# A change to a kernel

A Trainium2 kernel in raw Bass. Each change is traced through the code before it is run; then its result is given, and at the end why.

## The inputs

From the reference program:

~~~python
kernel_name = 'mk_macaron_d1_jaxref_r8_7b21a2'
_drawn_inputs = setup_inputs
def setup_inputs(seed: int=0):
    np.random.seed(seed)
    _w = jnp.asarray
    def _L0_attn_setup():
        import jax, jax.numpy as jnp
        import numpy as np
        HIDDEN = 256
        N_HEADS = 16
        N_KV_HEADS = 4
        HEAD_DIM = 128
        THETA = 10000.0
        MASK_NEG = -2.3819763e+38
        def apply_rotary_emb(x, theta=THETA):
            B, S, H, D = x.shape
            half = D // 2
            freqs = 1.0 / theta ** (jnp.arange(0, D, 2, dtype=jnp.float32) / D)
            ang = jnp.arange(S, dtype=jnp.float32)[:, None] * freqs[None, :]
            cos = jnp.cos(ang)[None, :, None, :]
            sin = jnp.sin(ang)[None, :, None, :]
            xf = x.astype(jnp.float32)
            x1, x2 = (xf[..., :half], xf[..., half:])
            real = x1 * cos - x2 * sin
            imag = x1 * sin + x2 * cos
            return jnp.concatenate([real, imag], axis=-1).astype(x.dtype)
        key = jax.random.key(seed)
        k1, k2, k3 = jax.random.split(key, 3)
        B, S = (2, 256)
        lim_qkv = 1.0 / np.sqrt(HIDDEN)
        lim_o = 1.0 / np.sqrt(N_HEADS * HEAD_DIM)
        x = jax.random.normal(k1, (B, S, HIDDEN), dtype=jnp.float32)
        Wqkv = jax.random.uniform(k2, (HIDDEN, (N_HEADS + 2 * N_KV_HEADS) * HEAD_DIM), minval=-lim_qkv, maxval=lim_qkv, dtype=jnp.float32)
        Wo = jax.random.uniform(k3, (N_HEADS * HEAD_DIM, HIDDEN), minval=-lim_o, maxval=lim_o, dtype=jnp.float32)
        return {'x': x, 'Wqkv': Wqkv, 'Wo': Wo}
    _L0_attn_in = _L0_attn_setup()
    def _L0_ffn_setup():
        import jax, jax.numpy as jnp
        import numpy as np
        B, T, D, F, E, K = (2, 128, 256, 96, 16, 2)
        key = jax.random.key(seed)
        k0, k1, k2, k3, k4 = jax.random.split(key, 5)
        scale = 0.02
        return {'x': jax.random.normal(k0, (B, T, D), dtype=jnp.float32), 'router_w': jax.random.normal(k1, (D, E), dtype=jnp.float32) * scale, 'gate_w': jax.random.normal(k2, (E, D, F), dtype=jnp.float32) * scale, 'up_w': jax.random.normal(k3, (E, D, F), dtype=jnp.float32) * scale, 'down_w': jax.random.normal(k4, (E, F, D), dtype=jnp.float32) * scale}
    _L0_ffn_in = _L0_ffn_setup()
    _d = {'L0_attn_x': _L0_attn_in['x'], 'L0_attn_Wqkv': _L0_attn_in['Wqkv'], 'L0_attn_Wo': _L0_attn_in['Wo'], 'L0_ffn_router_w': _L0_ffn_in['router_w'], 'L0_ffn_gate_w': _L0_ffn_in['gate_w'], 'L0_ffn_up_w': _L0_ffn_in['up_w'], 'L0_ffn_down_w': _L0_ffn_in['down_w']}
    _x0 = _d['L0_attn_x']
    _d['L0_attn_x'] = jax.random.normal(jax.random.fold_in(jax.random.key(seed), 1), (4, 512, 256), dtype=_x0.dtype)
    del _x0
    return _d
def setup_inputs(seed=0):
    import zlib
    import numpy as np
    out = dict(_drawn_inputs(seed))
    spreads = {}
    factors = {'L0_ffn_router_w': 8.0,
     'L0_ffn_gate_w': 7.789,
     'L0_ffn_up_w': 7.719,
     'L0_ffn_down_w': 7.69}
    for name, (base, spread) in spreads.items():
        noise = np.random.default_rng([zlib.crc32(name.encode()), seed]).standard_normal(out[name].shape)
        drawn = base * np.exp(spread * noise) if base else spread * noise
        out[name] = jnp.asarray(drawn.astype(out[name].dtype))
    for name, factor in factors.items():
        out[name] = (out[name] * factor).astype(out[name].dtype)
    return out
~~~

## The kernel

This version passes the check below. Parts that the changes do not touch are left out, as marked.

~~~python
from contextlib import ExitStack
import concourse.bass as bass
import numpy as np
from concourse import mybir
F32 = mybir.dt.float32
F32R = mybir.dt.float32r
BF16 = mybir.dt.bfloat16
I32 = mybir.dt.int32
U32 = mybir.dt.uint32
ALU = mybir.AluOpType
ACT = mybir.ActivationFunctionType
AX_X = mybir.AxisListType.X
P = 128
# ... lines 14 to 21 stand in the diff
        self.pairs = 2 * self.nt * P
# ... lines 23 to 29 stand in the diff
        self.E, _, self.F = gate
        self.T = self.S // P
        self.K = self.D // P
        self.H = wo[0] // P
        self.KV = (wqkv[1] // P - self.H) // 2
        self.G = self.H // self.KV
        self.N = self.B * self.T
        self.GU = 2 * self.K * self.F
        self.UQ = self.KV * 3
        self.UO = self.H // 2
        self.UA = self.UQ + self.UO
# ... lines 41 to 43 left out
def program(nc, A, z, ctx):
    B, S, D, E, F, T, K, G, KV, N = z.B, z.S, z.D, z.E, z.F, z.T, z.K, z.G, z.KV, z.N
    pools = []
# ... lines 47 to 55 stand in the diff
        return ctx.enter_context(nc.semaphore(name))
    with ExitStack() as own:
        wF_raw = sb("wF_raw", [P, 40, 512], F32, own)
        wA_raw = sb("wA_raw", [P, 40, 512], F32, own)
    with ExitStack() as own:
        wF_mask = sb("wF_mask", [P, 40, 1024], BF16, own)
    def routing(at, name):
        nt = MT if name == "C" else N
# ... lines 64 to 82 left out
    RW = D + 1
    with ExitStack() as own:
# ... lines 85 to 87 left out
        rowC = sb("rowC", [P, MT, RW], F32, own)
        C.update(placing(own, "C"))
    wF = sb("wF", [P, 40, 512], F32R)
    wA = sb("wA", [P, 40, 512], F32R)
    x = sb("x", [P, B, T, D], F32)
    xf = sb("xf", [P, K, S], F32)
    work = sb("work", [P, T * D], F32)
    ident = sb("ident", [P, P], F32)
# ... lines 96 to 101 stand in the diff
    mv = sb("mv", [P, 5, T], F32)
# ... lines 103 to 109 stand in the diff
        O.update(placing(own, "O"))
    prob1 = sb("prob1", [P, G, S], F32)
    prob0 = sb("prob0", [P, G, S - P], F32)
# ... lines 113 to 117 left out
    ssum = sb("ssum", [P, 2, G], F32)
    rinv = sb("rinv", [P, 4, G], F32)
    ps = ctx.enter_context(nc.psum_tensor("ps", [P, 8, 512], F32))
# ... lines 121 to 127 stand in the diff
    x_in = [sem(f"x_in{b}") for b in range(B)]
    w_hi = sem("w_hi")
    w_lo = sem("w_lo")
# ... lines 131 to 153 left out
    tab_done = sem("tab_done")
    weight_done = sem("weight_done")
    first_in = [sem(f"first_in{r}") for r in range(FR)]
# ... lines 157 to 163 stand in the diff
    h_done = sem("h_done")
    ht_ps = sem("ht_ps")
    ht_done = sem("ht_done")
    y_ps = sem("y_ps")
    y_evac = sem("y_evac")
    y_out = [sem(f"y_out{r}") for r in range(RING)]
    acc_in = [sem(f"acc_in{t}") for t in range(N)]
    gat_in = [sem(f"gat_in{r}") for r in range(GR)]
# ... lines 172 to 182 left out
    q_lo = sem("q_lo")
# ... lines 184 to 195 left out
    UB = KV * T
    PB = KV * T * (T + 1) // 2
    SBANK, TBANK, OBANK, WBANK, JBANK = 0, 3, 5, 6, 7
# ... lines 199 to 209 left out
    KCOL, VCOL, VALUES = G, G + 1, G + 2
# ... lines 211 to 253 left out
    def group_order(engine, g, table=None, first=False):
        out, due = [], carried.get((engine, g - 1), [])
        for item in (table or ORDER)[engine].split():
# ... lines 257 to 259 left out
            due = [(wait - 1, w) for wait, w in due]
            if what == "recip":
                out += [("ln", k, step) for step in (LN_FIRST if first else LN_AT).get(k, ())]
            if g == LN_GROUP and what in ("J", "Ja", "Jd") and n == VALUES:
                due = [(after, (what, k, -1 - kk)) for kk, after in enumerate(AX_AFTER[what])]
            out += [w for wait, w in due if wait == 0]
            due = [(wait, w) for wait, w in due if wait > 0]
        carried[engine, g] = due
        return out
    AX_AFTER = {"J": (3, 7), "Ja": (2, 5), "Jd": (2, 6)}
# ... lines 270 to 276 left out
    def task_count(k, col):
        more, k = divmod(k, UB)
# ... lines 279 to 295 left out
    AHEAD = 2
# ... lines 297 to 303 left out
        return G + 3 + JN * (B - 1) + sum(n >= 0 and k < g * T for k, n in order)
    PT_SLOT, A_SLOT, ODD, EVEN, XH = 0, 8, 12, 24, 36
# ... lines 306 to 318 stand in the diff
        return wF[:, PT_SLOT + 2 * (n % 4) + part]
    def a_at(k, part):
        return wF[:, A_SLOT + 2 * (k % 2) + part]
    def xh_at(kk):
        return wF[:, XH + kk]
    def xl_at(kk):
        return wF[:, XH + K + kk]
    def qkv_w(g, col, k, part):
        at = (col % 2) * D + k * P
# ... lines 328 to 330 left out
        at = (hq % 2) * D
# ... lines 332 to 334 left out
        at = (EVEN, ODD)[n] + 3
# ... lines 336 to 344 left out
    wF_flat = wF_raw[:].rearrange("p a c -> p (a c)")
    wA_flat = wA_raw[:].rearrange("p a c -> p (a c)")
    GU_AT, DN_AT = (0, 12 * 512), (12 * 512, EVEN * 512)
    def gu_w(n, at, width):
# ... lines 349 to 365 stand in the diff
        return xf[:].rearrange("p k s -> p (k s)")[:, t * D:(t + 1) * D]
    ROUTE = [O, O, C, O]
    def logit_row(q, t):
        if q.p == 2:
            return ROUTE[q.p]["L"][:, t * E:(t + 1) * E]
        return ps[:, logit_bank(q, t // 2), t * E:(t + 1) * E]
# ... lines 372 to 400 left out
        at = 2 * P if q.nt == MT else 2 * P + MT * E
# ... lines 402 to 404 left out
    XBANKS, GUBANKS, HBANK, YBANKS, LXBANKS, A0BANKS = (0, 1), (3, 4), 2, (WBANK, OBANK), (7, 6), (JBANK, OBANK)
# ... lines 406 to 416 left out
    def logits_at(q, h):
        return ps[:, logit_bank(q, h), 0:2 * E]
    def logits_of(q, h, t):
        at = t * E if q.p == 2 else (2 * h + t) * E
        return ps[:, logit_bank(q, h), at:at + P].rearrange("p (o e) -> p o e", e=E)
    def ranks_at(q):
        return ps[:, rank_bank(q), MT * E:MT * E + q.nt * E]
    def counts_at(q):
# ... lines 425 to 432 stand in the diff
        return ps[0:F, HBANK, 0:P]
    def y_bank(s):
        return YBANKS[s % 2] if s >= pools[2].tiles or s < ONE_YBANK else YBANKS[0]
    def y_at(s):
        return ps[:, y_bank(s), 0:D]
    def unit(u):
        return wA[:, 2 * u], wA[:, 2 * u + 1], wA_raw[:, 2 * u + 1]
    GU_PARTS, DN_PARTS = 4, 2
# ... lines 441 to 451 left out
        at = [int(L * (start + (end - start) * j / max(len(extra), 1))) for j in range(len(extra))]
# ... lines 453 to 489 left out
    AFTER = {
# ... lines 491 to 509 left out
    def third_pool(engine, g, items):
        due = [(int(len(items) * (start + (end - start) * j / len(steps))), n)
               for start, end, steps in SHARES[engine].get(g, []) for j, n in enumerate(steps)]
        out, after = [], AFTER[engine].get(g, {})
        for at, (what, k, n) in enumerate(items):
# ... lines 515 to 517 left out
            if step is not None:
                out.append(("third", 0, step))
        return out + [("third", 0, step) for place, step in due if place >= len(items)]
    def tail_of(engine):
        out = []
        for g in range(1, KV):
            items = [i for i in group_order(engine, g, ORDER_LAST if g == KV - 1 else None)
                     if not (i[0] in ("J", "Ja", "Jd") and i[2] < 0) and i[0] != "ln"]
            out += third_pool(engine, g, items)
# ... lines 527 to 544 stand in the diff
        return max(s for s in range(end) if s % RING == r)
    LOAD_FROM, SPLIT_FROM, LATE = 1, 9, z.UA - 2
    def split_at(at):
        u, odd = divmod(at - SPLIT_FROM, 2)
        return u if odd == 0 and 0 <= u < LATE else None
    def load_at(at):
        u, odd = divmod(at - LOAD_FROM, 2)
        return u if odd == 0 and 0 <= u < LATE else None
# ... lines 553 to 569 left out
    block = ctx.enter_context(nc.Block())
    def gate_up_weights(engine, n):
        width = E * z.GU // GU_PARTS
        for i in range(GU_PARTS):
            engine.dma_start((wF_flat, wA_flat)[n][:, GU_AT[n] + i * width:GU_AT[n] + (i + 1) * width],
                             A["wgu"][:, i * width:(i + 1) * width]).then_inc(w_in[n], 16)
    def down_weights(engine, n):
        width = E * D // DN_PARTS
        for i in range(DN_PARTS):
            engine.dma_start(wF_flat[0:F, DN_AT[n] + i * width:DN_AT[n] + (i + 1) * width],
                             A["wdn"][:, i * width:(i + 1) * width]).then_inc(w_in[n], 16)
    @block.sync
    def _(sp):
        def router_constants(q):
# ... lines 584 to 621 stand in the diff
                sp.dma_start(ident[:], A["ident"]).then_inc(ident_in, 16)
                router_constants(pools[0])
# ... lines 624 to 630 stand in the diff
        for u in range(LATE, z.UA):
            sp.dma_start(unit(u)[2], A["wattn"][u]).then_inc(raw_in[u], 16)
        sp.wait_ge(proj_done, projected(0))
        router_constants(pools[2])
        sp.wait_ge(proj_done, projected(1))
        rank_constants(pools[2])
        sp.wait_ge(proj_done, projected(KV - 1))
        gate_up_weights(sp, 1)
# ... lines 639 to 649 stand in the diff
        for t in range(T):
            sp.wait_ge(gadd_done, 2 * T * (B - 1) + 2 * (t + 1))
            sp.dma_start(A["out"][B - 1][:, t], x[:, B - 1, t]).then_inc(out_done, 16)
        sp.wait_ge(out_done, 16 * (B - 1 + T))
    @block.scalar
    def _(act):
        def load_unit(u):
            act.dma_start(unit(u)[2], A["wattn"][u]).then_inc(raw_in[u], 16)
        def weights(u):
            hi, rest, raw = unit(u)
            act.wait_ge(raw_in[u], 16)
            nc.scalar.activation(hi, raw, ACT.Copy).then_inc(w_hi, 1)
# ... lines 662 to 677 left out
        def lx_copy(q, h):
            at = q.halves + h
            act.wait_ge(lt_done, at + 1)
            if at >= 2:
                act.wait_ge(logit_done, at if q.p == 2 else at - 1)
            nc.scalar.activation(lx(q, h), ps[:, lx_bank(q, h)], ACT.Copy).then_inc(lx_done, 1)
# ... lines 684 to 692 stand in the diff
        def h_copy(s):
            act.wait_ge(ht_ps, s + 1)
            if s >= 2:
                act.wait_ge(y_ps, s - 1)
            nc.scalar.activation(hT[0:F, s % 2], h_at(s), ACT.Copy).then_inc(ht_done, 1)
        def first_head(i):
            if i in (24, 25):
                kk = i - 24
                act.wait_ge(a0T_done, 1)
                nc.scalar.activation(xh_at(kk), ps[:, A0BANKS[kk]], ACT.Copy).then_inc(ax_hi, 1)
            r = projected_at(i - 3)
            if r is not None and r <= G:
                rope_hi(0, -1, FIRST[r], counts=first_counts(r))
            r = projected_at(i - 1)
            if r is not None:
# ... lines 708 to 722 stand in the diff
                elif at == 2:
                    act.dma_start(sin[:], A["sin"]).then_inc(tab_in, 16)
                if q.p == 1:
                    first_head(i)
                    if i == q.ns - 1:
# ... lines 728 to 732 left out
        def ax_part(b, kk, n):
            act.wait_ge(proj_done, n + 1)
            nc.scalar.activation(xh_at(kk), ps[:, JBANK], ACT.Copy).then_inc(proj_act, 1)
        def task(b, k, col, counts=None):
# ... lines 737 to 742 left out
            if col == VCOL:
                act.wait_ge(rope_sum, c[1] - slot_left(col))
                nc.scalar.activation(ropeB[:, rope_slot(col)], ps[:, bank], ACT.Copy).then_inc(proj_act, 1)
                return
            if col == VALUES:
                if k >= 0:
                    act.wait_ge(pv_done, b * PB + max(tiles_before(g * T - T), 1))
                nc.scalar.activation(v_at(g, 0), ps[:, bank], ACT.Copy).then_inc(proj_act, 1)
# ... lines 751 to 759 left out
        def rope_hi(b, k, col, counts=None):
# ... lines 761 to 766 left out
            first, dst, part = (first_k(g), k_at(g, 0), slice(0, S)) if col == KCOL else \
                               (first_q(g, col), q_at(g, col, 0), slice(P, S))
            nc.scalar.activation(first, whole[:, 0:P], ACT.Copy)
            nc.scalar.activation(dst[:, part], whole[:, part], ACT.Copy).then_inc(q_hi, 1)
        def exp(b, k, h):
# ... lines 772 to 774 left out
            own = prob[k % 2][:, h, 0:(i + 1) * P]
            nc.scalar.activation(own, own, ACT.Exp, scale=-1.0, bias=nmax[:, k % 2, h:h + 1],
                                 accum_out=ssum[:, k % 2, h:h + 1]).then_inc(exp_done, 1)
        def pt_his(b, k, j):
# ... lines 779 to 783 left out
            nc.scalar.activation(pT_at(tb, 0), ps[:, TBANK + tb % 2], ACT.Copy).then_inc(pt_hi, 1)
        def a_his(b, k):
# ... lines 786 to 788 left out
            nc.scalar.activation(a_at(k, 0), ps[:, OBANK], ACT.Copy).then_inc(a_hi, 1)
        def do(b, items):
            for what, k, n in items:
# ... lines 792 to 799 left out
                elif what == "rope_hi":
                    rope_hi(b, k, n)
# ... lines 802 to 808 stand in the diff
                    normalise(pools[2], n)
                elif n < 12:
# ... lines 811 to 838 left out
    def _(dve):
        def link(ins):
            ins.then_inc(stat_step, 1)
# ... lines 842 to 870 left out
        def normalise(b, t0, done):
            for t in (t0, t0 + 1):
                ins = nc.vector.tensor_scalar(work[:, t * D:(t + 1) * D], x[:, b, t], mv[:, 0, t:t + 1], rs[:, 1, t:t + 1],
# ... lines 874 to 891 left out
        def find_top(q, first, last):
# ... lines 893 to 899 left out
            for t in range(first, last):
                ins = nc.vector.max_index(top_index(q, t), top_value(q, t), logit_row(q, t))
# ... lines 902 to 932 left out
        def places(q, part):
            r = ROUTE[q.p]
            end, count, first = (r["ex"][:, i] for i in (1, 4, 5))
# ... lines 936 to 958 left out
        def visits(q):
            r = ROUTE[q.p]
            scratch, first = r["ex"][:, 3], r["ex"][:, 5]
# ... lines 962 to 966 left out
            nc.vector.tensor_scalar(tab[:, q.p:q.p + 1], r["cnt"][:, 0:1], -1.0, None, ALU.add).then_inc(tab_done, 1)
# ... lines 968 to 978 left out
        def h(s):
            dve.wait_ge(silu_done, s + 1)
            nc.vector.tensor_tensor(sg[:, s % 2], sg[:, s % 2], gu_ps(s)[:, F:2 * F], ALU.mult).then_inc(h_done, 1)
        def evacuate(q, s):
            dve.wait_ge(y_ps, s + 1)
            if s >= RING:
                dve.wait_ge(y_out[s % RING], stored(s - RING))
# ... lines 986 to 992 stand in the diff
                norm_stats(stats, 0, t, t)
            if i == 19:
# ... lines 995 to 998 left out
            if i in (21, 22):
                for t in range(2 * (i - 21), 2 * (i - 20)):
                    ins = nc.vector.tensor_scalar(a0_row(t), x[:, 0, t], mv[:, 0, t:t + 1], rs[:, 1, t:t + 1],
                                                  ALU.subtract, ALU.mult)
                ins.then_inc(axn_done, 1)
# ... lines 1004 to 1039 left out
        def experts(n):
            for q, i, at in steps(n):
# ... lines 1042 to 1056 stand in the diff
                if q.p == 1:
                    first_norm(i)
                    do(0, BESIDE["dve"].get(i - q.ns, []))
# ... lines 1060 to 1063 left out
        def gather_add(j):
            t, k = pair(1, j)
            xs_t = x[:, t // T, t % T]
            dve.wait_ge(gat_in[j % GR], 16 * (j // GR + 1))
# ... lines 1068 to 1071 left out
            nc.vector.scalar_tensor_tensor(xs_t, gathered(j), share, xs_t, ALU.mult, ALU.add).then_inc(gadd_done, 1)
# ... lines 1073 to 1101 left out
        def early_norm(b, n):
# ... lines 1103 to 1113 left out
            else:
                own = slice(b * T, (b + 1) * T)
# ... lines 1116 to 1237 left out
        for part in (4, 5, 6):
            route(pools[0], part)
        shares(pools[0])
        for part in range(3):
# ... lines 1242 to 1246 left out
        for part in (3, 4, 5, 6):
            route(pools[1], part)
        shares(pools[1])
        for part in range(3):
# ... lines 1251 to 1260 left out
    def _(pool):
# ... lines 1262 to 1264 left out
        def place_of(q, k, t):
            t += 0 if q.p == 2 else q.t0
            return bass.IndirectOffsetOnAxis(ap=ROUTE[q.p]["to"][:, k, t:t + 1], axis=0)
        def scatter(q, n):
# ... lines 1269 to 1275 stand in the diff
            for k in range(2):
                nc.gpsimd.indirect_dma_start(out=xs[q.p][:], out_offset=place_of(q, k, n), in_=rows_of(q)[:, n],
                                             in_offset=None).then_inc(scattered[q.p], 16)
        def scatter_parts(q):
# ... lines 1280 to 1290 left out
            for part, rows in enumerate(parts):
                pool.wait_ge(first_in[2 * q.p + part], 16 * len(rows))
                own = slice(rows.start, rows.stop)
                nc.gpsimd.tensor_copy(row_weights(q)[:, own], wgt[:, q.t0 + rows.start:q.t0 + rows.stop]).then_inc(second_set, 1)
# ... lines 1295 to 1298 left out
        def gather(n, j):
            t, k = pair(n, j)
            q = next(q for q in pools if q.n == n and j in gathers_of(q))
            if j == gathers_of(q)[0]:
                pool.wait_ge(pos_done, q.p + 1)
                for r in range(RING):
                    pool.wait_ge(y_out[r], stored(last_in(r, q.end)))
            where = bass.IndirectOffsetOnAxis(ap=pos[:, k, t:t + 1], axis=0)
            if n == 1:
                if q.p == 2:
                    pool.wait_ge(y_evac, pools[3].tiles + min(j + 1, pools[3].ns - 1))
# ... lines 1310 to 1371 left out
    def _(pe):
        def mm(out, lhsT, rhs, start, stop):
            return nc.tensor.matmul(out, lhsT, rhs, start=start, stop=stop)
        third = {"logits": 0, "ranks": 0}
        def logit_transposes(q, h):
# ... lines 1377 to 1387 left out
            for t in range(2):
                for k in range(K):
                    ins = nc.tensor.transpose(ps[:, lx_bank(q, h), (t * K + k) * P:(t * K + k + 1) * P],
                                              row(q, 2 * h + t)[:, k * P:(k + 1) * P], ident[:])
            ins.then_inc(lt_done, 1)
        def logits(q, h):
# ... lines 1394 to 1396 left out
            pe.wait_ge(lx_done, q.halves + q.nh if q.p == 3 else at + 1)
            for t in range(2):
                for k in range(K):
                    columns = router_w(q, k).rearrange("p (o e) -> p o e", o=1).broadcast_to([P, P // E, E])
                    ins = mm(logits_of(q, h, t), lx(q, h)[:, (t * K + k) * P:(t * K + k + 1) * P], columns,
                             k == 0, k == K - 1)
            ins.then_inc(logit_done, 1)
            if q.p == 2:
                third["logits"] = copies(q, h)
        def ranks(q):
# ... lines 1407 to 1413 left out
            mm(R, upper(q), onehot(q, 0), True, False)
            by_tile = onehot(q, 1).rearrange("p (e t) -> p e t", e=E)
            mm(R.rearrange("p (e t) -> p e t", e=E)[:, :, 1:q.nt], ones(q), by_tile[:, :, 0:q.nt - 1], False, True)
            mm(counts_at(q), ones(q), by_tile[:, :, q.nt - 1], True, True).then_inc(rank_done, 1)
        def expert_of(q, s):
# ... lines 1419 to 1435 stand in the diff
            pe.wait_ge(h_done, s + 1)
            nc.tensor.transpose(h_at(s), sg[:, s % 2], ident[:]).then_inc(ht_ps, 1)
        def down(q, s, e):
# ... lines 1439 to 1441 left out
            elif s == pools[2].tiles:
# ... lines 1443 to 1445 left out
            if s >= 2:
                pe.wait_ge(y_evac, s - 1 if y_bank(s) != y_bank(s - 1) else s)
            mm(y_at(s), hT[0:F, s % 2], dn_w(q.n, e * D, D), True, True).then_inc(y_ps, 1)
        def beside(q, i):
            if q.p == 1 and i - q.ns in BESIDE["pe"]:
                do(0, BESIDE["pe"][i - q.ns])
            elif q.p == 1 and i == 23:
                pe.wait_ge(axn_done, 2)
                pe.wait_ge(y_evac, ONE_YBANK)
                for kk in range(K):
                    for t in range(T):
                        ins = nc.tensor.transpose(ps[:, A0BANKS[kk], t * P:(t + 1) * P],
                                                  a0_row(t)[:, kk * P:(kk + 1) * P], ident[:])
                ins.then_inc(a0T_done, 1)
            elif q.p == 1 and projected_at(i) is not None:
                r = projected_at(i)
                if r == 0:
                    pe.wait_ge(w_lo, LATE)
                    pe.wait_ge(ax_hi, K)
                    pe.wait_ge(ax_lo, K)
# ... lines 1466 to 1475 left out
        def experts(n):
            e = {}
            def load_expert(at):
                q = pool_of(at)
                if at == q.tiles:
                    pe.wait_ge(tab_done, q.p + 1)
# ... lines 1482 to 1496 stand in the diff
            if k >= 0:
                pe.wait_ge(proj_act, c[0])
                pe.wait_ge(proj_dve, c[2])
# ... lines 1500 to 1502 left out
        def ax_transposes(b, kk, c):
# ... lines 1504 to 1506 left out
            for t in range(T):
                ins = nc.tensor.transpose(ps[:, JBANK, t * P:(t + 1) * P], work[:, t * D + kk * P:t * D + (kk + 1) * P], ident[:])
            ins.then_inc(proj_done, 1)
        def task(b, k, col, counts=None):
# ... lines 1511 to 1516 left out
            if col == VALUES:
                pe.wait_ge(proj_act, c[0])
                for t in range(T):
                    ins = nc.tensor.transpose(ps[:, bank, t * P:(t + 1) * P], ropeB[:, rope_slot(VCOL), t * P:(t + 1) * P],
                                              ident[:])
            else:
                o = ps[:, bank]
                for kk in range(K):
                    mm(o, qkv_w(g, col, kk, 0), xh_at(kk), kk == 0, False)
                    mm(o, qkv_w(g, col, kk, 1), xh_at(kk), False, False)
                    ins = mm(o, qkv_w(g, col, kk, 0), xl_at(kk), False, kk == K - 1)
            ins.then_inc(proj_done, 1)
        def scores_of(b, k, h):
# ... lines 1530 to 1538 left out
            if i == 0:
                ins = mm(o, first_q(g, h), first_k(g), True, True)
            else:
                mm(o, q_at(g, h, 0)[:, rows], k_at(g, 0)[:, 0:(i + 1) * P], True, False)
                mm(o, q_at(g, h, 0)[:, rows], k_at(g, 1)[:, 0:(i + 1) * P], False, False)
                ins = mm(o, q_at(g, h, 1)[:, rows], k_at(g, 0)[:, 0:(i + 1) * P], False, True)
            ins.then_inc(s_done, 1)
        def prob_transposes(b, k, j):
# ... lines 1547 to 1553 left out
            for h in range(G):
                if j == 0:
                    pe.wait_ge(exp_done, b * UB * G + k * G + h + 1)
                ins = nc.tensor.transpose(ps[:, TBANK + tb % 2, h * P:(h + 1) * P], prob[k % 2][:, h, j * P:(j + 1) * P],
                                          ident[:])
            ins.then_inc(pt_done, 1)
        def values_of(b, k, j):
# ... lines 1561 to 1573 left out
            mm(o, v_at(g, 0)[:, keys], pT_at(tb, 1), False, j == i).then_inc(pv_done, 1)
        def project(b, k, half):
            g = (k // T) % KV
            pe.wait_ge(a_lo, b * UB + k + 1)
            if b == 0 and k == 0 and half == 0:
                pe.wait_ge(y_evac, NFIRST)
            elif wo_bank(b, k, half) == JBANK and k == LAST_GROUP:
                pe.wait_ge(proj_act, projected(KV - 1))
                pe.wait_ge(proj_dve, G + 2 + JB[2] * (B - 1) + sum(n >= 0 and n != VCOL and u < LAST_GROUP for u, n in order))
            elif b == B - 1 and LAST_GROUP < k and wo_bank(b, k, half) != OBANK:
                pe.wait_ge(xadd_done, G * (b * UB + k - 1) + 2 * half + 2)
            elif wo_bank(b, k, half) == WBANK:
                pe.wait_ge(xadd_done, G * (b * UB + k) + 2 * half)
            if b == 0 and k == 3 * T and half == 0:
                pe.wait_ge(w_lo, z.UA)
            for h in (2 * half, 2 * half + 1):
# ... lines 1590 to 1593 left out
                ins = mm(o, a_at(k, 1)[:, rows], wo_w(g, h, 0), False, True)
            ins.then_inc(wo_done, 1)
        def do(b, items):
            for what, k, n in items:
# ... lines 1598 to 1602 left out
                    values_of(b, k, n)
                elif what == "W":
                    project(b, k, n)
# ... lines 1606 to 1612 stand in the diff
                    logit_transposes(pools[2], n // 2)
                else:
                    logits(pools[2], n // 2)
        pe.wait_ge(ident_in, 16)
        for h in range(pools[0].nh):
            logit_transposes(pools[0], h)
        for h in range(pools[0].nh):
# ... lines 1620 to 1637 left out
def layouts(L0_attn_x, L0_attn_Wqkv, L0_attn_Wo, L0_ffn_router_w, L0_ffn_gate_w, L0_ffn_up_w, L0_ffn_down_w):
# ... lines 1639 to 1643 left out
    B, S, D, T, K, H, KV, G, E, F, N = z.B, z.S, z.D, z.T, z.K, z.H, z.KV, z.G, z.E, z.F, z.N
# ... lines 1645 to 1649 left out
    half = P // 2
# ... lines 1651 to 1682 left out
~~~

## The check

Each version is built for the chip and then run in the instruction-level simulator with its race detector on. The run must end, and the outputs must be finite and agree with the reference within bounds. A version can fail by a data race, a semaphore race, a deadlock, NaN or inf, wrong values, a read of memory that it has not written, or a refusal by the build. The simulator fills memory that was never written with NaN and refuses most reads of bytes that still belong to an earlier tile.

## Change 1, to the kernel above

~~~diff
--- before.py
+++ after.py
@@ -14,8 +14,8 @@
 EPS = 1e-5
 TOP = 3.4028234e38
 class Pool:
-    def __init__(self, z, p, n, b0, b1, tiles, halves):
-        self.p, self.n, self.b0, self.b1, self.tiles, self.halves = p, n, b0, b1, tiles, halves
+    def __init__(self, z, p, n, b0, b1, tiles, halves, at):
+        self.p, self.n, self.b0, self.b1, self.tiles, self.halves, self.at = p, n, b0, b1, tiles, halves, at
         self.nt = (b1 - b0) * z.T
         self.t0 = b0 * z.T
         self.nh = self.nt // 2
@@ -23,7 +23,7 @@
         self.tokens = n * z.N + self.t0
         self.nr = 2 * self.nt
         self.ns = self.nr + z.E - 1
-        self.end = tiles + self.ns
+        self.end, self.left = tiles + self.ns, at + self.nr
 class Sizes:
     def __init__(self, x, wqkv, wo, router, gate):
         self.B, self.S, self.D = x
@@ -47,9 +47,10 @@
     for n, b0, b1 in ((0, 0, 1), (0, 1, B), (1, 0, B - 1), (1, B - 1, B)):
         before = pools[-1] if pools else None
         pools.append(Pool(z, len(pools), n, b0, b1, before.end if before else 0,
-                          before.halves + before.nh if before else 0))
+                          before.halves + before.nh if before else 0, before.left if before else 0))
     MT = max(q.nt for q in pools)
     NFIRST = pools[1].end
+    TAB, TURNED = max(q.ns for q in pools), 5
     def sb(name, shape, dt, at=ctx):
         return at.enter_context(nc.sbuf_tensor("sb_" + name, shape, dt))
     def sem(name):
@@ -96,6 +97,7 @@
     wgt = sb("wgt", [P, N], F32)
     pos = sb("pos", [P, 2, N], I32)
     tab = sb("tab", [P, 4], I32)
+    row_tab = sb("row_tab", [1, 2 * TAB], I32)
     exponent = sb("exponent", [P, N], F32)
     spare = sb("spare", [P, 2], F32)
     stats = sb("stats", [P, T, 6], F32)
@@ -103,7 +105,7 @@
     rs = sb("rs", [P, 4, T], F32)
     early = sb("early", [P, 2, (B - 2) * T], F32)
     with ExitStack() as own:
-        xT = sb("xT", [P, 2, K * P], F32, own)
+        xT = sb("xT", [P, TURNED, D + 1], F32, own)
         sg = sb("sg", [P, 2, F], F32, own)
         hT = sb("hT", [P, 2, P], F32, own)
         O = routing(own, "O")
@@ -121,7 +123,7 @@
     xs = [nc.dram_tensor(f"xs{n}", (pools[n].pairs, RW), F32) for n in range(2)]
     xs += [xs[1], xs[0]]
     ys = [nc.dram_tensor(f"ys{q.p}", (q.ns * P, D), F32) for q in pools]
-    RING, XR, FR, GR = 8, 10, 4, 16
+    RING, XR, FR, GR = 8, 6, 4, 16
     PART_ROWS = [q.nt // 2 for q in pools[0:2] for _ in range(2)]
     w_in = [sem(f"w_in{n}") for n in range(2)]
     raw_in = [sem(f"raw_in{u}") for u in range(z.UA)]
@@ -157,7 +159,9 @@
     second_set = sem("second_set")
     scattered = [sem(f"scattered{p}") for p in range(4)]
     xg_in = [sem(f"xg_in{r}") for r in range(XR)]
+    row_tab_in = [sem(f"row_tab_in{p}") for p in range(4)]
     xt_ps = sem("xt_ps")
+    xt_kept = sem("xt_kept")
     xt_done = sem("xt_done")
     gu_done = sem("gu_done")
     silu_done = sem("silu_done")
@@ -306,13 +310,13 @@
     def set_base(g):
         return EVEN if g % 2 == 0 else ODD
     def q_at(g, h, part):
-        return wF[:, set_base(g) + 2 * h + part]
+        return wF[:, set_base(g) + 2 * (G - 1 - h) + part]
     def k_at(g, part):
         return wF[:, set_base(g) + 2 * G + part]
     def first_q(g, h):
-        return wF_raw[:, set_base(g) + 2 * h, 0:P]
+        return wF_raw[:, set_base(g) + 2 * (G - 1 - h), 0:P]
     def first_k(g):
-        return wF_raw[:, set_base(g) + 1, 0:P]
+        return wF_raw[:, set_base(g) + 2 * (G - 1) + 1, 0:P]
     def v_at(g, part):
         return wF[:, set_base(g) + 2 * G + 2 + part]
     def pT_at(n, part):
@@ -349,17 +353,25 @@
         return (wF_flat, wA_flat)[n][:, bass.ds(at + GU_AT[n], width)]
     def dn_w(n, at, width):
         return wF_flat[0:F, bass.ds(at + DN_AT[n], width)]
-    def tile_at(q, s):
-        r = s % XR
-        if r >= 7:
-            return work[:, (r - 7) * RW:(r - 6) * RW]
-        flat, base = ((wF_flat, 20 * 512), (wA_flat, 27 * 512))[q.n]
-        return flat[:, base + r * RW:base + (r + 1) * RW]
+    def block_rows(t):
+        half, at = divmod(t % XR, XR // 2)
+        home = xf[:].rearrange("p k s -> p (k s)") if half else work[:]
+        return home[:, at * RW:(at + 1) * RW]
+    KEPT = [(wF_flat, 20 * 512, RW, 0), (wF_flat, EVEN * 512, RW, pools[1].nr - 1), (wA_flat, 24 * 512, D, 0),
+            (wF_flat, 32 * 512, D, 0)]
+    def kept_block(q, r, width):
+        flat, base, pitch, last = KEPT[q.p]
+        at = base + pitch * (last - r if last else r)
+        return flat[:, at:at + width]
+    def block_of_visit(q, s, e):
+        flat, base, pitch, last = KEPT[q.p]
+        at = e * pitch + (base + (last - s) * pitch) if last else e * -pitch + (base + s * pitch)
+        return flat[:, bass.ds(at, D + 1 if q.n == 0 else D)]
     def rows_of(q):
         if q.p == 2:
             return rowC[:]
-        flat, at = (wF_flat, 24 * 512 + q.t0 * RW) if q.n == 0 else (wA_flat, 24 * 512)
-        return flat[:, at:at + q.nt * RW].rearrange("p (j c) -> p j c", c=RW)
+        at = 24 * 512 + 8 + q.t0 * RW if q.n == 0 else 36 * 512
+        return wF_flat[:, at:at + q.nt * RW].rearrange("p (j c) -> p j c", c=RW)
     def row(q, j):
         return rows_of(q)[:, j, 0:D]
     def a0_row(t):
@@ -425,8 +437,8 @@
         return ps[:, rank_bank(q), 2 * MT * E:2 * MT * E + E]
     def copies(q, h):
         return (1, 2, 3 + h, 3 + pools[2].nh)[q.p]
-    def x_at(s):
-        return ps[:, XBANKS[s % 2], 0:K * P]
+    def x_at(t):
+        return ps[:, XBANKS[t % 2], 0:K * P]
     def gu_ps(s):
         return ps[:, GUBANKS[s % 2]]
     def h_at(s):
@@ -527,18 +539,47 @@
         return out
     def steps(n):
         first, second = pools[2 * n:2 * n + 2]
+        if n == 0:
+            for q in (first, second):
+                for i in range(-2, q.ns + 2):
+                    yield q, i, q.tiles + i
+            return
         for i in range(-2, first.ns + second.ns + 2):
             q, at = (first, i) if i < first.ns else (second, i - first.ns)
             yield q, at, first.tiles + i
-    def has_tile(n, at):
-        return pools[2 * n].tiles <= at < pools[2 * n + 1].end
+    def has_tile(q, at):
+        if q.n == 0:
+            return q.tiles <= at < q.end
+        return pools[2].tiles <= at < pools[3].end
+    STARTS = {-2: (0, 1), -1: (2, 3)}, {0: (2, 3), 1: (4, 5)}
+    KEEPS = {-2: (0, 1), -1: (2, 3)}, {0: (2, 3), 2: (4, 5)}
+    def turned_blocks(q, at):
+        i = at - q.tiles if q.n == 0 else at - pools[2].tiles
+        out = [(q if q.n == 0 else pools[2], r) for r in STARTS[q.n].get(i, ())]
+        if q.n == 0 and 0 <= i and i + 4 < q.nr:
+            out.append((q, i + 4))
+        elif q.n == 1 and 2 <= i and i + 4 < pools[2].nr:
+            out.append((pools[2], i + 4))
+        elif q.n == 1 and 0 <= at + 4 - pools[3].tiles < pools[3].nr:
+            out.append((pools[3], at + 4 - pools[3].tiles))
+        return out
+    def kept_blocks(q, at):
+        i = at - q.tiles if q.n == 0 else at - pools[2].tiles
+        out = [(q if q.n == 0 else pools[2], r) for r in KEEPS[q.n].get(i, ())]
+        if q.n == 0 and 1 <= i and i + 3 < q.nr:
+            out.append((q, i + 3))
+        elif q.n == 1 and 3 <= i and i + 3 < pools[2].nr:
+            out.append((pools[2], i + 3))
+        elif q.n == 1 and 0 <= at + 3 - pools[3].tiles < pools[3].nr:
+            out.append((pools[3], at + 3 - pools[3].tiles))
+        return out
     def pool_of(at):
         return next(q for q in pools if at < q.end)
     def yo(s):
         at = 36 * 512 + (s % RING) * D
         return wA_flat[:, at:at + D]
-    def loaded(s):
-        return 16 * (s // XR + 1)
+    def loaded(t):
+        return 16 * (t // XR + 1)
     def stored(s):
         return 16 * (s // RING + 1)
     def last_in(r, end):
@@ -584,38 +625,61 @@
             sp.dma_start(ROUTE[q.p]["cf"][:], A["cf"]).then_inc(cf_in, 16)
         def rank_constants(q):
             sp.dma_start(ROUTE[q.p]["cb"][:], A["cb"]).then_inc(cb_in, 16)
-        def load_tile(q, s):
-            at = q.tiles + s
-            if s == 0:
-                sp.wait_ge(tab_done, q.p + 1)
-            e = nc.values_load(tab[s:s + 1, q.p:q.p + 1], engines=[mybir.EngineType.SP], min_val=max(s - q.nr + 1, 0),
-                               max_val=min(s, E - 1),
-                               skip_runtime_bounds_check_because="an expert's first visit comes after its number of visits")
-            if s == 0:
+        def table_row(q):
+            sp.wait_ge(tab_done, q.p + 1)
+            sp.dma_start(row_tab[0:1, q.p % 2 * TAB:q.p % 2 * TAB + q.ns],
+                         tab[0:q.ns, q.p:q.p + 1]).then_inc(row_tab_in[q.p], 16)
+        def load_block(q, r):
+            t = q.at + r
+            if r == 0:
                 sp.wait_ge(scattered[q.p], 16 * q.nt * (1 if q.n == 0 else 2))
-            if at >= XR:
-                sp.wait_ge(y_evac, at - XR + 1)
-            sp.dma_start(tile_at(q, at), xs[q.p][bass.ds(e * -P + s * P, P), :]).then_inc(xg_in[at % XR], 16)
+            if t >= XR:
+                sp.wait_ge(xt_kept, t - XR + 1)
+            width = RW if q.n == 0 else D
+            sp.dma_start(block_rows(t)[:, 0:width], xs[q.p][r * P:(r + 1) * P, 0:width]).then_inc(xg_in[t % XR], 16)
         def store_tile(q, s):
             at = q.tiles + s
             sp.wait_ge(y_evac, at + 1)
             sp.dma_start(ys[q.p][s * P:(s + 1) * P, :], yo(at)).then_inc(y_out[at % RING], 16)
         def mask(n):
             sp.dma_start(mask_slots(n), A["mask"]).then_inc(mask_in[n], 16)
-        def tiles(first, second, then, at):
-            loads = [(first, s) for s in range(first.ns)] + [(second, s) for s in range(second.ns)]
-            out = 0
-            for m, (q, s) in enumerate(loads):
-                if m == at:
+        def first_tiles():
+            early, late = pools[0:2]
+            for r in range(early.nr):
+                load_block(early, r)
+            for i in range(2, early.ns + 2):
+                if i == 6:
+                    table_row(late)
+                store_tile(early, i - 2)
+                if i == early.ns - RING + 1:
+                    for r in range(XR):
+                        load_block(late, r)
+            for i in range(-2, late.ns + 2):
+                if i >= 2:
+                    store_tile(late, i - 2)
+                for q, r in kept_blocks(late, late.tiles + i):
+                    if r + XR < late.nr:
+                        load_block(late, r + XR)
+                if i == late.nr + E - 4:
+                    sp.wait_ge(xt_done, late.tiles + late.nr + E - 5)
+                    mask(0)
+        def last_tiles(then):
+            early, late = pools[2:4]
+            blocks = [(early, r) for r in range(early.nr)] + [(late, r) for r in range(late.nr)]
+            for r in range(XR):
+                load_block(early, r)
+            n = XR
+            for i in range(late.end - early.tiles + 2):
+                if i >= 2:
+                    q = pool_of(early.tiles + i - 2)
+                    store_tile(q, early.tiles + i - 2 - q.tiles)
+                if i == XR:
                     then()
-                due = first.ns - RING if m == first.ns else m - XR + 1
-                while out < due:
-                    store_tile(*loads[out])
-                    out += 1
-                load_tile(q, s)
-            while out < len(loads):
-                store_tile(*loads[out])
-                out += 1
+                elif i == early.ns - 12:
+                    table_row(late)
+                while n < len(blocks) and n < i + 3 + XR and (n < early.nr or i >= early.ns - 10 + n - early.nr):
+                    load_block(*blocks[n])
+                    n += 1
         for b in range(B):
             sp.dma_start(x[:, b], A["x"][b]).then_inc(x_in[b], 16)
             if b == 0:
@@ -624,7 +688,8 @@
                 rank_constants(pools[0])
         gate_up_weights(sp, 0)
         down_weights(sp, 0)
-        tiles(pools[0], pools[1], lambda: mask(0), pools[0].ns + 1)
+        table_row(pools[0])
+        first_tiles()
         mask(1)
         for r in range(RING):
             sp.wait_ge(y_out[r], stored(last_in(r, NFIRST)))
@@ -639,11 +704,13 @@
         sp.wait_ge(pv_done, (B - 1) * PB + tiles_before(LAST_GROUP))
         down_weights(sp, 1)
         sp.wait_ge(wo_done, (G // 2) * ((B - 1) * UB + 2 * T))
+        table_row(pools[2])
+        sp.wait_ge(q_lo, (G + 1) * KV * B)
         def last_constants():
             sp.wait_ge(pt_done, B * PB)
             router_constants(pools[3])
             rank_constants(pools[3])
-        tiles(pools[2], pools[3], last_constants, XR)
+        last_tiles(last_constants)
         for b in range(B - 1):
             sp.wait_ge(gadd_done, 2 * T * (b + 1))
             sp.dma_start(A["out"][b], x[:, b]).then_inc(out_done, 16)
@@ -684,9 +751,29 @@
         def gap_tanh(q):
             act.wait_ge(gap_done, q.p + 1)
             nc.scalar.activation(gap(q, 1), gap(q, 0), ACT.Tanh, scale=-0.5).then_inc(gtanh_done, 1)
-        def xt_copy(s):
-            act.wait_ge(xt_ps, s + 1)
-            nc.scalar.activation(xT[:, s % 2], x_at(s), ACT.Copy).then_inc(xt_done, 1)
+        visited = {}
+        def visit(q, s):
+            at = s - q.tiles
+            if at == 0:
+                act.wait_ge(row_tab_in[q.p], 16)
+            if at % 4 == 0:
+                more = min(4, q.ns - at)
+                own = row_tab[0:1, q.p % 2 * TAB + at:q.p % 2 * TAB + at + more]
+                _, values = nc.values_load_multi_w_load_instructions(
+                    own, engines=[mybir.EngineType.Activation], min_val=max(at - q.nr + 1, 0),
+                    max_val=min(at + more - 1, E - 1),
+                    skip_runtime_bounds_check_because="an expert's first visit comes after its number of visits")
+                visited.update(enumerate(values))
+            act.wait_ge(xt_kept, q.at + min(at, q.nr - 1) + 1)
+            if s >= TURNED:
+                act.wait_ge(y_evac, s - TURNED + 1)
+            block = block_of_visit(q, at, visited[at % 4])
+            width = D + 1 if q.n == 0 else D
+            nc.scalar.activation(xT[:, s % TURNED, 0:width], block, ACT.Copy).then_inc(xt_done, 1)
+        def keep(q, r):
+            t = q.at + r
+            act.wait_ge(xt_ps, t + 1)
+            nc.scalar.activation(kept_block(q, r, D), x_at(t), ACT.Copy).then_inc(xt_kept, 1)
         def silu(s):
             act.wait_ge(gu_done, s + 1)
             nc.scalar.activation(sg[:, s % 2], gu_ps(s)[:, 0:F], ACT.Silu).then_inc(silu_done, 1)
@@ -708,15 +795,16 @@
                 task(0, -1, FIRST[r], counts=first_counts(r))
         def experts(n):
             for q, i, at in steps(n):
-                if has_tile(n, at):
+                if has_tile(q, at):
                     silu(at)
-                if has_tile(n, at + 2) and (n == 0 or i + 2 >= AHEAD or q.p == 3):
-                    xt_copy(at + 2)
-                if has_tile(n, at - 1):
+                if has_tile(q, at + 2):
+                    visit(pool_of(at + 2), at + 2)
+                if has_tile(q, at - 1):
                     h_copy(at - 1)
-                if n == 0 and split_at(at) is not None:
+                own = n == 0 and has_tile(q, at)
+                if own and split_at(at) is not None:
                     weights(split_at(at))
-                if q.n == 0 and load_at(at) is not None:
+                if own and load_at(at) is not None:
                     load_unit(load_at(at))
                 elif at == 0:
                     act.dma_start(cos[:], A["cos"]).then_inc(tab_in, 16)
@@ -802,7 +890,7 @@
                 elif what == "weights":
                     weights(n)
                 elif what == "X":
-                    xt_copy(pools[2].tiles + n)
+                    keep(pools[2], n)
                 elif what == "silu":
                     nc.scalar.activation(spare[:, 1:2], exponent[:, 0:1], ACT.Silu)
                 elif n < 8:
@@ -986,7 +1074,14 @@
             if q.n == 1:
                 nc.vector.tensor_copy(yo(s), y_at(s)).then_inc(y_evac, 1)
                 return
-            nc.vector.tensor_scalar(yo(s), y_at(s), tile_at(q, s)[:, D:D + 1], None, ALU.mult).then_inc(y_evac, 1)
+            nc.vector.tensor_scalar(yo(s), y_at(s), xT[:, s % TURNED, D:D + 1], None, ALU.mult).then_inc(y_evac, 1)
+        def keep(q, r):
+            t = q.at + r
+            dve.wait_ge(xt_ps, t + 1)
+            ins = nc.vector.tensor_copy(kept_block(q, r, D), x_at(t))
+            if q.n == 0:
+                ins = nc.vector.tensor_copy(kept_block(q, r, RW)[:, D:RW], block_rows(t)[:, D:RW])
+            ins.then_inc(xt_kept, 1)
         def first_norm(i):
             for t in {16: (0, 1), 17: (2,), 18: (3,)}.get(i, ()):
                 dve.wait_ge(acc_in[t], accumulated(1))
@@ -1042,15 +1137,21 @@
                 if q.p == 2 and i == 0:
                     x_add(B - 1, UB - 1, 0)
                     x_add(B - 1, UB - 1, 1)
-                if has_tile(n, at):
+                if has_tile(q, at):
                     h(at)
+                if q.p == 2 and i <= 2:
+                    for block in kept_blocks(q, at):
+                        keep(*block)
                 if q.p == 2 and i == 0:
                     x_add(B - 1, UB - 1, 2)
                     x_add(B - 1, UB - 1, 3)
                     dve.wait_ge(xadd_done, G * UB * B)
-                if has_tile(n, at - 2):
+                if has_tile(q, at - 2):
                     evacuate(pool_of(at - 2), at - 2)
-                if n == 0 and split_at(at - 1) is not None:
+                if not (q.p == 2 and i <= 2):
+                    for block in kept_blocks(q, at):
+                        keep(*block)
+                if n == 0 and has_tile(q, at) and split_at(at - 1) is not None:
                     weights_low(split_at(at - 1))
                 if q.p == 0 and i == 3:
                     visits(pools[1])
@@ -1269,7 +1370,7 @@
             if n == 0:
                 pool.wait_ge(weight_done, q.p + 1)
                 pool.wait_ge(to_done, q.p + 1)
-                pool.wait_ge(xt_ps, NFIRST)
+                pool.wait_ge(xt_ps, pools[1].left)
                 pool.wait_ge(xn_done[q.p], q.nt)
             elif q.p == 3:
                 pool.wait_ge(y_evac, q.tiles - RESULTS_LEFT + 2 * n)
@@ -1419,17 +1520,20 @@
             return nc.values_load(tab[s:s + 1, q.p:q.p + 1], engines=[mybir.EngineType.PE], min_val=max(s - q.nr + 1, 0),
                                   max_val=min(s, E - 1),
                                   skip_runtime_bounds_check_because="an expert's first visit comes after its number of visits")
-        def tile_transposes(q, s):
-            pe.wait_ge(xg_in[s % XR], loaded(s))
+        def turn(q, r):
+            t = q.at + r
+            pe.wait_ge(xg_in[t % XR], loaded(t))
+            if t >= 2:
+                pe.wait_ge(xt_kept, t if t == pools[2].at + AHEAD else t - 1)
             for k in range(K):
-                ins = nc.tensor.transpose(x_at(s)[:, k * P:(k + 1) * P], tile_at(q, s)[:, k * P:(k + 1) * P], ident[:])
+                ins = nc.tensor.transpose(x_at(t)[:, k * P:(k + 1) * P], block_rows(t)[:, k * P:(k + 1) * P], ident[:])
             ins.then_inc(xt_ps, 1)
         def gate_up(q, s, e):
             pe.wait_ge(xt_done, s + 1)
             if s == 0:
                 pe.wait_ge(lcopy_done, copies(pools[1], 0))
             for k in range(K):
-                ins = mm(gu_ps(s)[:, 0:2 * F], xT[:, s % 2, k * P:(k + 1) * P], gu_w(q.n, e * z.GU + k * 2 * F, 2 * F),
+                ins = mm(gu_ps(s)[:, 0:2 * F], xT[:, s % TURNED, k * P:(k + 1) * P], gu_w(q.n, e * z.GU + k * 2 * F, 2 * F),
                          k == 0, k == K - 1)
             ins.then_inc(gu_done, 1)
         def h_transpose(s):
@@ -1482,15 +1586,15 @@
                 e[at] = expert_of(q, at - q.tiles)
             load_expert(pools[2 * n].tiles)
             for q, i, at in steps(n):
-                if has_tile(n, at):
+                if has_tile(q, at):
                     gate_up(q, at, e[at])
-                if has_tile(n, at + 2) and (n == 0 or i + 2 >= AHEAD or q.p == 3):
-                    tile_transposes(pool_of(at + 2), at + 2)
-                if has_tile(n, at) and has_tile(n, at + 1):
+                for block in turned_blocks(q, at):
+                    turn(*block)
+                if has_tile(q, at) and at + 1 < pools[2 * n + 1].end:
                     load_expert(at + 1)
-                if has_tile(n, at - 2):
+                if has_tile(q, at - 2):
                     down(q, at - 2, e[at - 2])
-                if has_tile(n, at - 1):
+                if has_tile(q, at - 1):
                     h_transpose(at - 1)
                 beside(q, i)
         def bank_free(k, c):
@@ -1606,7 +1710,7 @@
                 elif what == "J":
                     task(b, k, n)
                 elif what == "X":
-                    tile_transposes(pools[2], pools[2].tiles + n)
+                    turn(pools[2], n)
                 elif n == 12:
                     ranks(pools[2])
                 elif n % 2 == 0:
~~~

### Trace

1. Hunks in order.
- `Pool` gains `at`, `left = at + nr`; `TAB`, `TURNED = 5`; new `row_tab` [1, 2·TAB] I32; `xT` becomes [P, 5, 257].
- `XR` 10→6; new semaphores `row_tab_in[4]`, `xt_kept`.
- `q_at`, `first_q`, `first_k` reverse head order.
- `tile_at` is replaced by `block_rows` (`work`/`xf`), `KEPT`, `kept_block`, `block_of_visit`; `rows_of` moves.
- `x_at`, `loaded` count blocks; `steps(0)` runs the pools one after the other; `turned_blocks`, `kept_blocks`.
- SP: `table_row`, `load_block`, `first_tiles`, `last_tiles`, a `q_lo` wait.
- ACT: `visit`, `keep`; DVE: `keep`, `evacuate` reads `xT`; POOL: `xt_ps` count; PE: `turn`, `gate_up` slot.

2. Sizes. B=4, T=4, K=2, E=16, F=96, G=4, KV=4, RW=257. nt = 4, 12, 12, 4; nr = 8, 24, 24, 8; ns = 23, 39, 39, 23; tiles = 0, 23, 62, 101, last end 124; at = 0, 8, 32, 56. TAB=39, NFIRST=62.

3. `table_row`. It copies `tab[0:ns, p]`, a partition column of I32, into one row of partition 0: same dtype, SP queue, 23 or 39 four-byte runs. `visits` writes `tab[:, p]` and raises `tab_done`, which SP waits for. Pools 0/2 use columns 0–38, pools 1/3 columns 39–77. `table_row(pools[2])` overwrites pool 0's columns after the `y_out` waits for NFIRST, so pool 0's loads are long issued. `table_row(pools[3])` overwrites pool 1's columns equally late. The reader waits `row_tab_in[q.p] >= 16`.

4. Space in `wF_flat`, phase n=0 (fp32 columns). Down weights end at 6144+4096 = 10240. KEPT[0] spans 10240 to 10240+8·257 = 12296. `rows_of` pool 0 starts at 12288+8 = 12296, ends 13324; pool 1 ends 16408. KEPT[1] starts at 12288, 24·257 long, ends 18456, block r at 12288+257·(23−r). So KEPT[1] overlaps pool 0's block 7 (12039–12296), both row areas, and slot 36 (`XH`, from 18432) by 24 columns with block 0.

5. Is block 0 of pool 1 safe against `xh_at(0)`? `first_head(24)` writes slot 36 at pool 1 step 24. Block 0 is read by a visit s with s−e = 0, so s ≤ 15, issued by ACT at step ≤ 13. The writer is also ACT, after `silu(at)` waiting `gu_done`, which follows `xt_done` of visit 24, raised after those earlier visits in a FIFO queue. Ordered through PE.

6. KEPT[1] against the row areas. Keep of pool 1 block 0 waits `xt_ps >= 9`; that turn waits `xg_in`; that load waits `scattered[1] >= 192`, so pool 1's rows are read out. Pool 0's rows were read out under `scattered[0]`. Block 23 (12288–12545) is kept at step 20, after pool 0's last visit has fed `y_evac` on the same DVE queue. PE logit transposes of pool 1's rows precede its placement, and so its scatter. This closes.

7. Pool 0 by hand. Turns: step −2 blocks 0,1; step −1 blocks 2,3; steps 0–3 blocks 4–7. Keeps: −2: 0,1; −1: 2,3; steps 1–4: blocks 4–7. `turn(t)` waits `xt_kept >= t−1`, i.e. keep t−2 of the same bank t%2. Turn 6 (step 2) needs keep 4 (DVE step 1): available. `visit` s at step s−2 waits `xt_kept >= min(s,7)+1`; visit 4 at step 2 needs keep 4, step 1. Loads 6, 7 wait `xt_kept >= 1, 2`; `xt_kept` is raised by the weight-column copy, the last read of `block_rows`. SP issues them before any store. No cycle.

8. `xT` slot s%5. `visit` waits `y_evac >= s−4`, evacuation of s−5, the last reader of the slot (column D). Visit s is at step s−2, evacuate s−5 at step s−3: earlier. `evacuate` reads `xT[:, s%5, 256]` after `y_ps`, which chains back to `xt_done`. Width 257 is written for n=0; n=1 reads only 256 columns.

9. Switch to pool 1. SP: `table_row(late)` at i=6 waits `tab_done >= 2`, raised at DVE step 3. At i = 23−8+1 = 16, after store 14, SP waits `scattered[1]` and loads t=8…13, waiting `xt_kept >= 3…8`. Tiles up to 22 need `y_out` of tiles ≤ 14, all stored before the block, so pool 0 drains without SP. Late loop: load r+6 follows keep r in step order; turn of r=6 (step 2) needs the load issued at SP step −2. Turn 23 (step 19) needs the load after keep 17 (step 14). `loaded(t)`: t=14 gives `xg_in[2] >= 48`, third use. Correct.

10. `mask(0)` at i=36 waits `xt_done >= 23+24+11 = 58`: pool 1 visits 0–34 done. Visits 35–38 remain, with e ≤ 15, so they read blocks 20–23, columns 12288 to 12288+4·257 = 13316, inside slots 24–26. `mask_slots` is left out. With the reversed `q_at`, head 3 takes slots 24–25 and head 2 slots 26–27, written last in group 0; the timing (`projected_at`, `FIRST`) is left out. These `rope_hi` writes are on ACT beside the visits. `first_k` moves with head 0 to slot +7, consistent for writer and reader.

11. `xf` and `work` as load targets. `a0_row` lives in `xf` and is written at step 21–22; the last turn from `block_rows` is step 19, last keep step 20, after `xt_ps`; DVE's `h` at step 21 waits `silu_done`, which chains back through `gu_done` and `xt_done` to the `xt_kept` of the last block in `xf`. For n=1, `sp.wait_ge(q_lo, 80)` precedes the loads; other users of `xf` are left out.

12. Phase n=1. "X" turns and ACT keeps t=32,33 (AHEAD=2). Turn 32 waits `xt_kept >= 31`, turn 33 waits 32; both came from DVE. ACT raises 33, 34. Turn 34 waits 34 (the special case), so DVE's next increments follow both of ACT's: one order only. ACT keep of 32 waits `xt_ps >= 33`, which needs only count 31; could it precede DVE's keep of t=31? That keep ran at pool 1 step 20, and the load of t=32 sits after SP's `y_out` waits for NFIRST. Ordered. Turns: step 0: 2,3; step 1: 4,5; step 2: 6. Keeps: 0: 2,3; 2: 4,5; 3: 6. Visit 4 (step 2) needs keep 4 at DVE step 2, after `h(64)`, needing `silu(64)`, issued before the visit. Turn 6 needs count 37, keep 4; PE issues `gate_up(64)` first. No cycle.

13. Pool 3. Turns r at global step 35+r, keeps at 36+r; visit r at 37+r. SP loads n=24+r at i ≥ 29+r; early loads n < i+9 wait keep n−6 ≤ i+2, kept at step i at the latest. At load 24 (i=29) SP has stored tiles to 27 and blocks on `scattered[3]`; tiles to 32 can evacuate, `y_evac` to 95. Scatter waits `y_evac >= 101 − RESULTS_LEFT + 2n`, n ≤ 3; the constant is left out. KEPT[3] is 16384–18432, rows at 18432–19460, down weights 6144–10240; KEPT[2] in `wA` 12288–18432 ends where `yo` begins. Gate-up set 1 covers `wA` 6144–12288. Disjoint.

14. Operands. ACT copy with register offset from SBUF to SBUF fp32; DVE copy from PSUM fp32; banks 0/1 are read by one engine after `xt_ps`. Offsets stay in range: the looser `min_val`/`max_val` over four values widens the static range of `block_of_visit` by up to three blocks, which for KEPT[2] could reach `yo` or the weights only in analysis, not in executed addresses. SBUF grows by about 312 bytes per partition for `row_tab`; `xT` stands in a `with ExitStack() as own:` scope whose bytes `prob1` and `prob0` use again; the total cannot be formed.

15. Weighing. No printed line yields a certain fault. Possible ones depend on unseen lines: `mask(0)` beside visits 35–38, `RESULTS_LEFT`, SBUF room. The riskiest new access is the mask DMA over KEPT[1], closed by `sp.wait_ge(xt_done, 58)` for blocks 0–19. The forecast is a pass, with a data race next.

Verdict before the run: it passes the check (chance of passing: 62 in 100).

### Result

The version passed the check. It also gave the right result on a Trainium2 chip.

## Why change 1 passed

A near version deadlocked:

~~~text
DeadlockException: Deadlock detected!
simulate(): machine quiescent with 18 timeline(s) still parked — deadlock:
  core 0 I-10601: parked on SemWait { wait: SyncWait { sync_type: semaphore, id: 166, ant_name: Some("xg_in0"), wait_mode: sem_ge_imm, wait_value: Some(32), wait_reg: None }, receive_overhead_ns: 12 }
  core 0 I-5134: parked on SemWait { wait: SyncWait { sync_type: semaphore, id: 184, ant_name: Some("y_ps"), wait_mode: sem_ge_imm, wait_value: Some(1), wait_reg: None }, receive_overhead_ns: 7 }
[cut]
~~~

From that version to this one:

~~~diff
--- before.py
+++ after.py
@@ -646,5 +646,5 @@
         def first_tiles():
             early, late = pools[0:2]
-            for r in range(XR):
+            for r in range(early.nr):
                 load_block(early, r)
             for i in range(2, early.ns + 2):
@@ -652,11 +652,8 @@
                     table_row(late)
                 store_tile(early, i - 2)
-                if i == 2:
-                    for r in range(XR, early.nr):
-                        load_block(early, r)
-                elif i == early.ns - RING + 1:
+                if i == early.ns - RING + 1:
                     for r in range(XR):
                         load_block(late, r)
-            for i in range(-1, late.ns + 2):
+            for i in range(-2, late.ns + 2):
                 if i >= 2:
                     store_tile(late, i - 2)
@@ -1143,5 +1140,5 @@
                 if has_tile(q, at):
                     h(at)
-                if q.p == 2 and i == 0:
+                if q.p == 2 and i <= 2:
                     for block in kept_blocks(q, at):
                         keep(*block)
@@ -1152,5 +1149,5 @@
                 if has_tile(q, at - 2):
                     evacuate(pool_of(at - 2), at - 2)
-                if not (q.p == 2 and i == 0):
+                if not (q.p == 2 and i <= 2):
                     for block in kept_blocks(q, at):
                         keep(*block)
~~~

The tightest place is the order of SP's in-order queue around the ring of `XR = 6` block slots. Pool 0 has `nr` = 8 blocks, so blocks 6 and 7 reuse slots 0 and 1, and `turn` for t = 6 waits `xg_in[0] >= loaded(6)` = 32.

PE runs `steps(0)` in program order. At step 2 it issues `gate_up`, then the turn of block 6, and only then `down` of tile 0, which raises `y_ps` to 1. `evacuate` of tile 0 waits for that, and `store_tile(early, 0)` waits `y_evac >= 1`.

The near version placed the loads of blocks 6 and 7 under `if i == 2:`, after `store_tile(early, i - 2)`. SP waited for the evacuation, DVE waited for `y_ps`, and PE waited for a load that SP had not issued. The message shows both ends: `xg_in0` at 32 and `y_ps` at 1.

This version writes `for r in range(early.nr): load_block(early, r)` before any store. Loads 6 and 7 wait only `xt_kept >= 1` and `>= 2`, the keeps of step −2, which need turns 0 and 1 alone. The rule comes from the code: a load must stand ahead of any store whose evacuation needs that load. The chip run also gave the right result.

The trace in hindsight. Step 7 met the reported deadlock: "SP issues them before any store" is a line the near version lacked. Step 13 was false in one range: for n = 1 the down weights start at `DN_AT[1]` = `EVEN * 512`, so they span 12288–16384 of `wF_flat`, not 6144–10240. They end where `KEPT[3]` begins, so the areas are still disjoint. Steps 10, 11, 13 and 14 rested on left-out lines (`mask_slots`, `projected_at`, `FIRST`, the other users of `xf`, `RESULTS_LEFT`, the SBUF total) and said so. The pass settles these for the check: no race was reported for `mask(0)` beside visits 35–38, the pool 3 scatter wait did not block, and the build found room. Step 15 named the mask DMA as the riskiest access; the near run shows the SP queue order was the place that actually broke.

To carry over. When a DMA ring shrinks below the number of blocks, so that later loads share one issuing queue with stores, follow each store's wait back through the consumer engines' program order and check that no load it depends on is issued after it.
